# A change to a kernel

A Trainium2 kernel in raw Bass. Each change is traced through the code before it is run; then its result is given, and at the end why.

## The kernel

This version passes the check below. Parts that the changes do not touch are left out, as marked.

~~~python
from contextlib import ExitStack
import concourse.bass as bass
import numpy as np
from concourse import mybir
F32 = mybir.dt.float32
F32R = mybir.dt.float32r
ACT = mybir.ActivationFunctionType
ALU = mybir.AluOpType
AX = mybir.AxisListType
P = 128
EPS = 1e-5
ROPE_BASE = 10000.0
MATS = "qkvo"
KC = 4
T = 2
LAG = 8
# ... lines 17 to 22 stand in the diff
    places = {}
    def put(place, *step):
        places.setdefault(place, []).append(step)
    def weight_rows(place, rows, gap, lead):
        for n, row in enumerate(rows):
            put(place + gap * n - lead, "w_load", *row)
            put(place + gap * n, "w_high", *row)
            put(place + gap * n + LOW, "w_low", *row)
    def layer_rows(layer, m):
        return [(layer, m, c) for c in range(KC)]
    def spread(first, count, units):
        last = {}
        for n, unit in enumerate(units):
            place = first + n * count // len(units)
            put(place, *unit)
            last[unit[:4]] = place
        return last
    def project(m, i, t):
        return [("project", m, i, t, c) for c in range(KC)]
    def turns(last):
        for step, place in last.items():
# ... lines 44 to 51 left out
    for i in range(-1, N):
# ... lines 53 to 69 left out
        if ahead < N:
# ... lines 71 to 87 left out
            if ahead < N - 1:
                turns(spread(p + 52, 14, q))
        if i >= 1:
            put(p + (14 if i == N - 1 else 20), "res_load", i - 1)
            spread(p + 36, 9, [("project", "o", i - 1, t, c) for cs in (range(KC - 1), (KC - 1,)) for t in range(T) for c in cs])
            put(p + 47, "store", i - 1)
# ... lines 94 to 100 stand in the diff
                    put(p + begins[c], "early", c, j)
        if i == B - 2:
            weight_rows(p + 6, layer_rows(1, "k"), 3, 8)
            weight_rows(p + 19, layer_rows(1, "q"), 3, 8)
            weight_rows(p + 31, layer_rows(1, "v"), 3, 8)
        if i == B:
            weight_rows(p + 48, layer_rows(1, "o"), 3, 8)
        if i == N - 2:
# ... lines 109 to 124 stand in the diff
        put(4 * c + 4 + LOW, "w_low", *row)
    yield ("warm", WARM_START)
    yield ("pick",)
# ... lines 128 to 131 left out
    for row in rows["k"]:
        yield ("w_load", *row)
    for row in rows["q"]:
# ... lines 135 to 140 left out
    def split(m, cs, after=None):
# ... lines 142 to 147 left out
        for kind in ("rope_high", "rope_low", "spill"):
# ... lines 149 to 155 left out
    for half in range(2):
        yield ("turn_x", 0, half)
    for half in range(2):
# ... lines 159 to 162 left out
    for row in rows["v"]:
# ... lines 164 to 168 left out
    yield from (step for step in early if step[0] in ("stats", "norm"))
    yield from project("q", 0, 0)
    yield from (step for step in early if step[0] == "scale")
# ... lines 172 to 175 left out
    yield from (step for step in early if step[0] in turns_of_x)
# ... lines 177 to 182 left out
    for place in sorted(place for place in places if place < 0):
        yield from places.pop(place)
    for t in range(T):
        yield from project("v", 0, t)
    HEADS = 16 * N
    for n in range(HEADS + LAG + 6):
        for part in range(3):
            if part == 0 and n < HEADS:
# ... lines 191 to 196 stand in the diff
    for t in range(T):
        yield ("project", "o", N - 1, t, KC - 1)
    yield ("store", N - 1)
def block_kernel(nc, x, condT, ctxT, lnT, lnb, attnT, w1T, b1, w2T, b2, cos, sin, pick, ident_in, x1, x2, out):
    B, L, D = x.shape
    H = 2 * pick.shape[1]
    HD = D // H
    HALF = HD // 2
    F = b1.shape[1] * P
    HG = H // 2
    FC = F // P
    ROWS = 3 * HD
    OH = 4
    MROWS = ROWS + 2 * OH
    N_ITEMS = 2 * B
    order = list(stage_order(B))
    kinds = {}
    nth = {}
    for step in order:
        kinds[step[0]] = kinds.get(step[0], 0) + 1
        nth[step] = kinds[step[0]]
    products, raw_turn = {}, {}
    for step in order:
        if step[0] == "project" and step[4] == KC - 1:
            products[step[1:4]] = len(products) + 1
    ropes = {}
# ... lines 223 to 231 left out
    NW = 4
    slot_loads, turn = [0] * NW, 0
    for step in order:
# ... lines 235 to 244 left out
    for step in order:
        if step in raw_turn:
# ... lines 247 to 250 left out
    for step in order:
        if step[0] == "turn_x":
            bank_users.append(step)
        elif (step[0] == "project" and step[4] == 0) or step[0] in ("mod", "mod_turn", "early"):
# ... lines 255 to 263 stand in the diff
            return whole.enter_context(nc.semaphore(name))
        def keep(name, shape, dt=F32):
            return whole.enter_context(nc.sbuf_tensor(name, shape, dt))
        ident = keep("ident", [P, P])
        gb = keep("gb", [P, 3, 2 * KC, B])
        neg_half = keep("neg_half", [P, 4])
        w_hi, w_lo = (keep(f"w_{part}", [P, 4 * KC, D], F32R) for part in ("hi", "lo"))
# ... lines 271 to 273 left out
        x_out, b1_in = sem("x_out"), sem("b1_in")
# ... lines 275 to 284 left out
        w_split = sem("w_split")
        with ExitStack() as stage:
            def sb(name, shape, dt=F32):
                return stage.enter_context(nc.sbuf_tensor(name, shape, dt))
            w_raw = sb("w_raw", [P, NW, D])
            ln_b = sb("ln_b", [P, 3, 2 * KC])
# ... lines 291 to 297 stand in the diff
            rstd_in = sb("rstd_in", [P, T])
            rstd = sb("rstd", [P, T])
            xT = sb("xT", [P, KC, L])
            (x_hi, ctx_hi), (x_lo, ctx_lo) = ([both[:, n, :, :] for n in range(2)] for both in (xx_hi, xx_lo))
            rope_c = [sb(f"rope_c{n}", [P, 2, L]) for n in range(2)]
            rope_s = sb("rope_s", [P, 2, L])
            NT = 2
            rot_hi, rot_lo = (sb(f"rot_{part}", [P, NT, 2, L], F32R) for part in ("hi", "lo"))
            NG = 3
            qT = sb("qT", [MROWS, NG, HG, L], F32R)
            kT = sb("kT", [MROWS, NG, HG, L], F32R)
# ... lines 309 to 334 stand in the diff
            spilled = {m: [sem(f"spilled_{m}{t}") for t in range(T)] for m in "qk"}
            stack_in = {m: [sem(f"stack_{m}{n}") for n in range(2)] for m in "qk"}
            STACKS = {"q": 2, "k": 3}
            mod_done, mod_turned, x_turned, product_done, scores_done, max_turned, weigh_done, mix_done, rows_used = (
# ... lines 339 to 357 stand in the diff
                return w[:, row, :].rearrange("p (s h d) -> p h s d", s=2, d=HALF)
            def bank(step):
                return bank_turn[step] % NB
            def bank_left(step):
# ... lines 362 to 364 left out
                old = bank_users[n]
# ... lines 366 to 376 left out
                if old[0] == "early":
                    return early_kept, nth[old]
                return mod_summed, nth[old]
            def score_bank(step):
                return score_turn[step] % NS
            def scores_left(step):
                n = score_turn[step] - NS
# ... lines 384 to 390 stand in the diff
                if i < B and i % 2 == 0 or B <= i < N_ITEMS and m in "kv" or i == N_ITEMS + 1:
                    return ctx_hi, ctx_lo
                return x_hi, x_lo
            def x_users(i):
                before = i - 2 if i < B or i > N_ITEMS else i - 1
                readers = "qkv" if before < B else "q" if i <= N_ITEMS else "kv"
                return max(products[m, before, t] for m in readers for t in range(T))
            def raw_row(layer, m, c):
# ... lines 399 to 401 left out
                return w_raw[:, slot, :], raw_in[slot], 16 * loads
            def raw_left(step):
                old = raw_before[step]
                if old is None:
                    return None
                if old[0] == "w_load":
                    return w_split, nth["w_low", *old[1:]]
# ... lines 409 to 415 stand in the diff
                return x_low_done, nth["x_low", i, half]
            def last_use(m, layer, c):
                return nth["project", m, layer * B + B - 1, 1, c]
            def rot_free(n):
                m, i, t = list(ropes)[n - 1 - NT]
                return spilled[m][t], 32 * (i + 1)
            def attention_tensor(eng):
                for step in order:
# ... lines 424 to 434 left out
                    elif kind == "mod":
# ... lines 436 to 439 left out
                        for c in range(KC):
                            if n:
                                slot, loads = raw_turn["mod_load", n, h, c]
                                eng.wait_ge(raw_in[slot], 16 * loads)
                                row = w_raw[:, slot, :]
                            else:
                                eng.wait_ge(first_in[h][c // 2], 16)
                                row = first_mods[h][c]
# ... lines 448 to 477 left out
                    elif kind == "project":
# ... lines 479 to 485 left out
                        for j, (a, w) in enumerate(((hi, w_hi), (hi, w_lo), (lo, w_hi))):
                            if m in "vo":
                                ins = eng.matmul(ps_g[:, b, :], a[:, c, t * P:(t + 1) * P], w[:, row, :],
                                                 start=c == 0 and j == 0, stop=c == KC - 1 and j == 2)
                                continue
                            for s in range(2):
                                ins = eng.matmul(ps_g[:, b, s * L:(s + 1) * L], w[:, row, (T * s + t) * P:(T * s + t + 1) * P], a[:, c, :],
                                                 start=c == 0 and j == 0 and s == 0, stop=c == KC - 1 and j == 2, skip_group_check=True)
                        ins.then_inc(product_done if c == KC - 1 else rows_used, 1)
                    elif kind == "scores":
                        n = step[1]
                        G, j = divmod(n, HG)
                        if j == 0:
                            for m in "kq":
                                eng.wait_ge(stack_in[m][G % 2], 16 * STACKS[m] * (G // 2 + 1))
                        for t in range(T):
                            ins = eng.matmul(ps_s[:, score_bank(step), t * L:(t + 1) * L], qT[0:ROWS, G % NG, j, t * P:(t + 1) * P],
                                             kT[0:ROWS, G % NG, j, :], start=True, stop=True)
                        ins.then_inc(scores_done, 1)
                    elif kind == "max_turn":
                        G, half = step[1:]
                        eng.wait_ge(max_split, nth[step])
                        if G == 0:
                            eng.wait_ge(parts_cleared, 1)
                        for t in range(T):
                            ins = eng.transpose(ps_s[0:MROWS, score_bank(step), t * P:(t + 1) * P],
                                                max_parts[:, t, :], ident[:, :])
                        ins.then_inc(max_turned, 1)
# ... lines 514 to 521 stand in the diff
                            ins = eng.matmul(ps_s[:, score_bank(step), t * L:(t + 1) * L], kT[:, G % NG, j, t * P:(t + 1) * P],
# ... lines 523 to 547 stand in the diff
                    eng.dma_start(pick_sb[ROWS + s * OH:ROWS + (s + 1) * OH, :], pick[0:OH, 0:OH]).then_inc(small_in["pick"], 16)
                eng.dma_start(ident[:, :], ident_in).then_inc(small_in["ident"], 16)
                eng.dma_start(ln_b[:, :, :], lnb).then_inc(small_in["lnb"], 16)
                for step in order:
                    kind = step[0]
                    if kind == "w_high":
                        layer, m, c = step[1:]
                        raw, loaded, value = raw_row(layer, m, c)
                        row = m if layer == "ffn" else MATS.index(m) * KC + c
# ... lines 557 to 565 left out
                        eng.activation(by_halves(w_hi, row, m), raw, ACT.Copy).then_inc(w_hi_done, 1)
                    elif kind == "mod_copy":
                        n, h = step[1:]
                        eng.wait_ge(mod_done, nth[step])
                        if h:
                            eng.wait_ge(mod_turned, nth[step] - 1)
# ... lines 572 to 588 stand in the diff
                            ins = eng.activation(xT[:, k, :], ps_g[:, bank(step), c * L:(c + 1) * L], ACT.Identity,
                                                 bias=gb[:, layer, KC + k, b:b + 1], scale=gb[:, layer, k, b:b + 1])
                        ins.then_inc(x_full, 1)
                    elif kind == "x_high":
                        i, half = step[1:]
                        eng.wait_ge(x_full, nth[step])
# ... lines 595 to 597 left out
                        eng.activation(sides("q", i)[0][:, ks, :], xT[:, ks, :], ACT.Copy).then_inc(x_hi_done, 1)
                    elif kind == "ctx_split":
# ... lines 600 to 603 left out
                        for half in range(2):
                            ks = slice(2 * half, 2 * half + 2)
                            eng.activation(ctx_hi[:, ks, :], xT[:, ks, :], ACT.Copy).then_inc(ctx_hi_done, 1)
                    elif kind == "project" and step[1] == "v" and step[4] == KC - 1:
                        i, t = step[2:4]
                        eng.wait_ge(product_done, products["v", i, t])
                        if i >= NV and t == 0:
                            eng.wait_ge(mix_done, KC * (i - NV + 1))
                        eng.activation(v_sb[i % NV][:, t, :], ps_g[:, bank(("project", "v", i, t, 0)), :],
                                       ACT.Copy).then_inc(v_done, 1)
                    elif kind == "rope_high":
                        n = ropes[step[1:]]
                        eng.wait_ge(rope_added, n)
                        if n > NT:
                            eng.wait_ge(*rot_free(n))
                        eng.activation(rot_hi[:, n % NT, :, :], rope_c[n % 2][:, :, :], ACT.Copy).then_inc(rot_hi_done, 1)
                    elif kind == "max_copy":
                        G, half = step[1:]
                        step = ("max_turn", G, half)
# ... lines 623 to 653 stand in the diff
                eng.memset(neg_half[:, :], -0.5).then_inc(constants_set, 1)
                eng.memset(cond_sb[:, KC * B:(KC + 1) * B], 0.0).then_inc(cond_padded, 1)
                for step in order:
# ... lines 657 to 693 left out
                    elif kind == "w_low":
                        layer, m, c = step[1:]
                        raw = raw_row(layer, m, c)[0]
                        row = m if layer == "ffn" else MATS.index(m) * KC + c
# ... lines 698 to 700 left out
                    elif kind == "pick":
                        eng.wait_ge(small_in["pick"], 2 * 16)
                        for r in range(NG):
                            for half in range(2):
                                eng.tensor_copy(kT[ROWS:MROWS, r, OH * half:OH * (half + 1), :],
                                                pick_sb[ROWS:MROWS, :].unsqueeze(2).broadcast_to([2 * OH, OH, L])).then_inc(picked, 1)
                    elif kind == "project" and step[1] in "qk" and step[4] == KC - 1:
# ... lines 708 to 710 left out
                        if n == 1:
                            eng.wait_ge(small_in["cos"], 16)
                            eng.wait_ge(small_in["sin"], 16)
                        eng.wait_ge(product_done, products[m, i, t])
                        if n > 2:
                            eng.wait_ge(rot_lo_done, n - 2)
                        pair = ps_g[:, b, :].rearrange("p (s l) -> p s l", s=2)
                        eng.tensor_tensor(rope_c[n % 2][:, :, :], pair, cos_sb[:, :].unsqueeze(1).broadcast_to([P, 2, L]),
# ... lines 719 to 725 stand in the diff
                        if t == 0:
                            eng.wait_ge(res_in, 16 * (i + 1))
                        eng.tensor_tensor(res[:, t, :], ps_g[:, bank(("project", "o", i, t, 0)), :], res[:, t, :],
                                          ALU.add).then_inc(res_added, 1)
                    elif kind == "early":
# ... lines 731 to 743 stand in the diff
                        eng.wait_ge(scores_done, n + 1)
                        if j == 0 and G >= 2:
                            eng.wait_ge(max_split, 2 * (G - 1))
                        eng.tensor_reduce(neg_max[G % 2][:, :, j], ps_s[:, score_bank(step), :].rearrange("p (t l) -> p t l", l=L),
                                          AX.X, ALU.max, negate=True).then_inc(max_done, 1)
                    elif kind == "max_split":
                        G, half = step[1:]
# ... lines 751 to 768 stand in the diff
                    if kind == "norm":
                        i = step[1]
                        eng.wait_ge(norm_var, i + 1)
                        if i:
                            eng.wait_ge(x_normed, T * i)
                        eng.tensor_tensor(rstd[:, :], rstd_in[:, :], neg_half[:, 0:T], ALU.pow).then_inc(rstd_done, 1)
                    elif kind == "x_low":
                        i, half = step[1:]
                        ks = slice(2 * half, 2 * half + 2)
                        eng.wait_ge(x_hi_done, nth["turn_x", i, half])
                        hi, lo = sides("q", i)
                        eng.tensor_tensor(lo[:, ks, :], xT[:, ks, :], hi[:, ks, :].bitcast(F32), ALU.subtract).then_inc(x_low_done, 1)
                    elif kind == "ctx_split":
                        i = step[1]
                        for half in range(2):
                            ks = slice(2 * half, 2 * half + 2)
# ... lines 785 to 807 stand in the diff
                    if i:
                        eng.wait_ge(x_turned, nth["turn_x", i - 1, 1])
                    if layer:
                        eng.wait_ge(x_out, 16 * (i - B + 1))
                    eng.dma_start(xn[:, :, :], (x, x1, x2)[layer][b].rearrange("(t p) d -> p t d", p=P)).then_inc(x_in, 16)
                eng.dma_start(cond_sb[:, 0:KC * B].rearrange("p (c b) -> p c b", b=B), condT.rearrange("(c p) b -> p c b", p=P)).then_inc(small_in["cond"], 16)
                for step in order:
# ... lines 815 to 817 left out
                    elif kind == "turn_x" and step[2] == 1 and step[1] + 1 < N_ITEMS + 2:
                        load_x(step[1] + 1)
                    elif kind == "mod_load":
                        n, h, c = step[1:]
# ... lines 822 to 828 stand in the diff
                        if left := raw_left(step):
                            eng.wait_ge(*left)
                        eng.dma_start(w_raw[:, slot, :], source[:, c, :]).then_inc(raw_in[slot], 16)
                    elif kind == "first_load":
                        layer, m, c = step[1:]
                        eng.dma_start(first_q[c], attnT[layer, MATS.index(m), c * P:(c + 1) * P, :]).then_inc(first_q_in[c], 16)
                    elif kind == "w_load":
                        layer, m, c = step[1:]
# ... lines 837 to 839 left out
                        if layer == "ffn":
                            eng.dma_start(hidden_view(m, w_raw[:, slot, :]), hidden_row(m)).then_inc(raw_in[slot], 16)
                        else:
                            eng.dma_start(w_raw[:, slot, :],
                                          attnT[layer, MATS.index(m), c * P:(c + 1) * P, :]).then_inc(raw_in[slot], 16)
# ... lines 845 to 895 left out
        with ExitStack() as stage:
            def sb(name, shape, dt=F32):
                return stage.enter_context(nc.sbuf_tensor(name, shape, dt))
# ... lines 899 to 901 left out
            PER = U // L
            PAIRS = FC // 2
            W_PLACE = {1: 0, 2: 1, 4: 2, 5: 3, 6: 4, 7: 5, 3: 6}
            X_PLACE = {n: n - 1 for n in range(1, 8)}
# ... lines 906 to 908 left out
            X_ORDER = (1, 2, 3, 7, 5, 6, 4)
# ... lines 910 to 913 left out
            NR = 4
# ... lines 915 to 934 left out
            ps_y = stage.enter_context(nc.psum_tensor("ps_y", [P, UT, 512], F32))
            ps_h = stage.enter_context(nc.psum_tensor("ps_h", [P, 4, 512], F32))
# ... lines 937 to 1017 left out
            def bank(p, n):
                return BANK[n] if n in BANK else 3 * (p % 2)
# ... lines 1020 to 1338 left out
            def hidden_sync(eng):
# ... lines 1340 to 1371 left out
                for step in hidden:
# ... lines 1373 to 1380 left out
                    elif step[0] == "down" and step[2] == FC - 1:
                        u = step[1]
                        for j in range(PER):
                            into, rows = res if j == 0 else f_more, out[u * PER + j].rearrange("(t p) d -> p t d", p=P)
# ... lines 1385 to 1388 left out
                            for t in range(T):
                                eng.wait_ge(y_added, UT * u + j * T + t + 1)
                                eng.dma_start(rows[:, t, :], into[:, t, :]).then_inc(f_out[j], 16)
# ... lines 1392 to 1400 left out
                block.vector(hidden_vector)
                block.gpsimd(hidden_gpsimd)
                block.sync(hidden_sync)
# ... lines 1404 to 1412 stand in the diff
    import concourse.bacc as bacc
    from concourse.bass_utils import run_bass_kernel_spmd
    a = {n: np.asarray(v) for n, v in locals().items() if n not in ("bacc", "run_bass_kernel_spmd")}
    B, L, D = a["x"].shape
    half = 16
    cos, sin = rope_tables(L, half)
# ... lines 1419 to 1423 left out
    arrays = {
# ... lines 1425 to 1436 left out
        "pick": np.tile(np.eye(D // (2 * half) // 2, dtype=np.float32), (2, 1)),
# ... lines 1438 to 1441 left out
    ins = [nc.dram_tensor(f"in_{n}", v.shape, mybir.dt.from_np(v.dtype), kind="ExternalInput").ap() for n, v in arrays.items()]
# ... lines 1443 to 1447 left out
~~~

## The check

Each version is built for the chip and then run in the instruction-level simulator with its race detector on. The run must end, and the outputs must be finite and agree with the reference within bounds. A version can fail by a data race, a semaphore race, a deadlock, NaN or inf, wrong values, a read of memory that it has not written, or a refusal by the build. The simulator fills memory that was never written with NaN and refuses most reads of bytes that still belong to an earlier tile.

## Change 1, to the kernel above

~~~diff
--- before.py
+++ after.py
@@ -17,6 +17,7 @@
 WARM_START, WARM_X = 14, 14
 LOW = 5
 EARLY = 8
+BY_ACT = 2
 NE = 3
 def stage_order(B):
     N = 2 * B
@@ -94,7 +95,7 @@
         if i == N - 1:
             put(p + 52, "res_load", i)
             for c in range(KC - 1):
-                spread(p + (58, 66, 78)[c], 6, [("project", "o", i, t, c) for t in range(T)])
+                spread(p + (58, 66, 83)[c], 6, [("project", "o", i, t, c) for t in range(T)])
         if i == N - 1:
             for j, begins in enumerate(((28, 31, 34), (49, 56, 86))):
                 for c in range(NE):
@@ -109,16 +110,17 @@
             weight_rows(p + 45, [("ffn", k, 0) for k in (0, 2, 4, 1, 3, 5, 6, 7)], 5, 15)
     for G in range(2 * N):
         for half in range(2):
-            put(24 * G + 12 * half + 10, "max_split", G, half)
+            put(24 * G + 12 * half + 12, "log", G, half)
+            put(24 * G + 12 * half + 13, "max_split", G, half)
             put(24 * G + 12 * half + 19, "max_turn", G, half)
             put(24 * G + 12 * half + 20, "max_copy", G, half)
         if G:
             put(24 * G - 20, "stack", "k", G)
             put(24 * G - 17, "stack", "q", G)
-    for quad in range(4 * N):
-        place = 3 * (4 * quad + LAG + 5) + 2
-        for n, kind in enumerate(("mix", "invert", "divide", "o_split", "o_low")):
-            put(place + 2 * n, kind, quad)
+    for G in range(2 * N):
+        place = 3 * (8 * G + LAG + 9) + 2
+        for n, kind in enumerate(("mix", "o_split", "o_low")):
+            put(place + 2 * n, kind, G)
     rows = {m: layer_rows(0, m) for m in MATS}
     for c, row in enumerate(rows["o"]):
         put(4 * c + 4, "w_high", *row)
@@ -191,6 +193,8 @@
                 yield ("scores", n)
             if part == 1 and n >= LAG and n - LAG < HEADS:
                 yield ("weigh", n - LAG)
+            if part == 2 and n < HEADS:
+                yield ("total", n)
             for step in places.pop(3 * n + part, ()):
                 yield step
     assert not places, places
@@ -255,9 +259,9 @@
             bank_users.append(step)
     bank_turn = {step: n for n, step in enumerate(bank_users)}
     NB = 3
-    score_users = [step for step in order if step[0] in ("scores", "weigh", "max_turn")]
+    score_users = [step for step in order if step[0] in ("scores", "weigh", "max_turn", "mix")]
     score_turn = {step: n for n, step in enumerate(score_users)}
-    NS = 4
+    NS = 5
     with ExitStack() as whole:
         turned = {m: nc.dram_tensor(f"{m}_turned", (2, D, 2, L), F32, kind="Internal").ap() for m in "qk"}
         def sem(name):
@@ -291,7 +295,7 @@
             cond_sb = sb("cond_sb", [P, (KC + 1) * B])
             cos_sb = sb("cos_sb", [P, L])
             pick_sb = sb("pick_sb", [P, OH])
-            sin_sb = sb("sin_sb", [P, 2, L])
+            sin_sb = sb("sin_sb", [P, L])
             xn = sb("xn", [P, T, D])
             stats = sb("stats", [P, T, 6])
             mv = sb("mv", [P, T, 2])
@@ -309,26 +313,24 @@
             NV = 3
             v_sb = [sb(f"v_sb{n}", [P, T, D]) if n == (N_ITEMS - 1) % NV else v_kept[(N_ITEMS - 2 - n) % NV == 0] for n in range(NV)]
             neg_max = [sb(f"neg_max{n}", [P, T, HG]) for n in range(2)]
+            total = [sb(f"total{n}", [P, T, HG]) for n in range(2)]
+            log_sb = [sb(f"log_sb{n}", [P, T, OH]) for n in range(2)]
+            shift = sb("shift", [P, T, OH])
             max_parts = sb("max_parts", [P, T, MROWS])
-            NP = 6
+            NP = 10
             prob = sb("prob", [P, NP, T, L])
-            sums_sb = sb("sums_sb", [P, NP, L])
-            ones = sb("ones", [P, HD])
-            o_sb = sb("o_sb", [P, L])
             o_hi = sb("o_hi", [P, KC, L], F32R)
             o_lo = sb("o_lo", [P, KC, L], F32R)
             def psum(name, n):
                 return stage.enter_context(nc.psum_tensor(name, [P, n, 512], F32))
             ps_s = psum("ps_s", NS)
             ps_g = psum("ps_g", NB)
-            ps_o = psum("ps_o", 1)
-            prob_row, sums_row = prob.rearrange("p n t l -> p (n t l)"), sums_sb.rearrange("p n l -> p (n l)")
-            first_mods = [[prob_row[:, c * D:(c + 1) * D] for c in range(KC)],
-                          [prob_row[:, (KC + c) * D:(KC + c + 1) * D] for c in range(2)] + [sums_row[:, c * D:(c + 1) * D] for c in range(2)]]
+            prob_row = prob.rearrange("p n t l -> p (n t l)")
+            first_mods = [[prob_row[:, (KC * h + c) * D:(KC * h + c + 1) * D] for c in range(KC)] for h in range(2)]
             first_in = [[sem(f"first_mod_in{h}{part}") for part in range(2)] for h in range(2)]
             first_q = [v_sb[1 + c // 2][:, c % 2, :] for c in range(KC)]
             first_q_in = [sem(f"first_q_in{c}") for c in range(KC)]
-            mod_parts = [sums_row[:, 2 * D:3 * D], w_raw[:, 0, :], w_raw[:, 0, :]]
+            mod_parts = [prob_row[:, 2 * KC * D:(2 * KC + 1) * D], w_raw[:, 0, :], w_raw[:, 0, :]]
             small_in = {name: sem(f"{name}_in") for name in ("cond", "lnb", "ident", "pick", "cos", "sin")}
             x_in, res_in, ctx_in = (sem(n) for n in ("x_in", "res_in", "ctx_in"))
             raw_in = [sem(f"raw_in{n}") for n in range(NW)]
@@ -339,19 +341,19 @@
                 sem(n) for n in ("mod_done", "mod_turned", "x_turned", "product_done", "scores_done",
                                  "max_turned", "weigh_done", "mix_done", "rows_used"))
             mod_copied = sem("mod_copied")
-            w_hi_done, x_full, x_hi_done, ctx_hi_done, rot_hi_done, v_done, maxes_copied, exp_done, log_done, den_inverted, o_hi_done = (
+            w_hi_done, x_full, x_hi_done, ctx_hi_done, rot_hi_done, v_done, maxes_copied, exp_done, total_done, log_done, o_hi_done = (
                 sem(n) for n in ("w_hi_done", "x_full", "x_hi_done", "ctx_hi_done", "rot_hi_done", "v_done",
-                                 "maxes_copied", "exp_done", "log_done", "den_inverted", "o_hi_done"))
+                                 "maxes_copied", "exp_done", "total_done", "log_done", "o_hi_done"))
             parts_cleared = sem("parts_cleared")
             cond_padded = sem("cond_padded")
             early_done, early_kept = sem("early_done"), sem("early_kept")
             constants_set, picked, mod_summed, mod_added, norm_stats, norm_means, norm_var, x_normed, x_low_done, ctx_low_done = (
                 sem(n) for n in ("constants_set", "picked", "mod_summed", "mod_added", "norm_stats", "norm_means", "norm_var",
                                  "x_normed", "x_low_done", "ctx_low_done"))
-            cos_done, rope_taken, rot_lo_done, max_done, max_hi_done, max_split, o_divided, o_lo_done, res_added = (
-                sem(n) for n in ("cos_done", "rope_taken", "rot_lo_done", "max_done", "max_hi_done",
-                                 "max_split", "o_divided", "o_lo_done", "res_added"))
-            rstd_done, rope_added, ones_set, halves_added = (sem(n) for n in ("rstd_done", "rope_added", "ones_set", "halves_added"))
+            cos_done, rope_taken, max_done, shift_done, max_hi_done, max_split, o_lo_done, res_added = (
+                sem(n) for n in ("cos_done", "rope_taken", "max_done", "shift_done", "max_hi_done",
+                                 "max_split", "o_lo_done", "res_added"))
+            rstd_done, rope_added, rot_lo_done, maxes_spread = (sem(n) for n in ("rstd_done", "rope_added", "rot_lo_done", "maxes_spread"))
             def by_halves(w, row, m):
                 if m not in ("q", "k"):
                     return w[:, row, :]
@@ -384,7 +386,7 @@
                 if n < 0:
                     return None
                 old = score_users[n]
-                return {"scores": max_done, "weigh": exp_done, "max_turn": maxes_copied}[old[0]], nth[old]
+                return {"scores": total_done, "weigh": exp_done, "max_turn": maxes_copied, "mix": o_lo_done}[old[0]], nth[old]
             def sides(m, i):
                 if m == "o":
                     return o_hi, o_lo
@@ -409,7 +411,7 @@
                 return mod_turned, nth["mod_turn", *old[1:3]]
             def x_ready(m, i, c):
                 if m == "o":
-                    return o_lo_done, KC * i + c + 1
+                    return o_lo_done, 2 * i + c // 2 + 1
                 half = c // 2
                 if m in "kv" and i >= B:
                     return ctx_low_done, 2 * (i - B) + half + 1
@@ -514,8 +516,8 @@
                     elif kind == "weigh":
                         n = step[1]
                         G, j = divmod(n, HG)
-                        if j % OH == 0:
-                            eng.wait_ge(maxes_copied, nth["max_turn", G, j // OH])
+                        if j % OH < 2:
+                            eng.wait_ge(maxes_spread if j % OH else maxes_copied, nth["max_turn", G, j // OH])
                         if n == 0:
                             eng.wait_ge(picked, 2 * NG)
                         for t in range(T):
@@ -523,25 +525,21 @@
                                              qT[:, G % NG, j, :], start=True, stop=True)
                         ins.then_inc(weigh_done, 1)
                     elif kind == "mix":
-                        quad = step[1]
-                        i, c = divmod(quad, KC)
-                        eng.wait_ge(exp_done, OH * (quad + 1))
-                        if c == 0:
+                        G = step[1]
+                        i, g = divmod(G, 2)
+                        b = score_bank(step)
+                        eng.wait_ge(exp_done, HG * (G + 1))
+                        if g == 0:
                             eng.wait_ge(v_done, values[i, 1])
-                        if quad:
-                            eng.wait_ge(o_divided, quad)
-                        for k in range(T):
-                            for j in range(OH):
-                                ins = eng.matmul(ps_o[j * HD:(j + 1) * HD, 0, 0:L],
-                                                 v_sb[i % NV][:, k, c * P + j * HD:c * P + (j + 1) * HD],
-                                                 prob[:, (OH * quad + j) % NP, k, :], start=k == 0, stop=k == T - 1)
-                        if quad == 0:
-                            eng.wait_ge(ones_set, 1)
-                        eng.wait_ge(halves_added, OH * (quad + 1))
-                        for j in range(OH):
-                            ins = eng.matmul(ps_o[j * HD:(j + 1) * HD, 0, L:2 * L], ones[:, :],
-                                             sums_sb[:, (OH * quad + j) % NP, :], start=True, stop=True)
-                        ins.then_inc(mix_done, 1)
+                        for c in (2 * g, 2 * g + 1):
+                            cols = slice((c % 2) * L, (c % 2 + 1) * L)
+                            for k in range(T):
+                                for j in range(OH):
+                                    n = OH * (KC * i + c) + j
+                                    ins = eng.matmul(ps_s[j * HD:(j + 1) * HD, b, cols],
+                                                     v_sb[i % NV][:, k, c * P + j * HD:c * P + (j + 1) * HD],
+                                                     prob[:, n % NP, k, :], start=k == 0, stop=k == T - 1)
+                            ins.then_inc(mix_done, 1)
             def attention_scalar(eng):
                 eng.preload_act_table_set("natural_log_exp_and_others")
                 for s in range(2):
@@ -572,17 +570,16 @@
                         eng.activation(mod_parts[n], ps_g[:, bank(("mod", n, h)), :], ACT.Copy).then_inc(mod_copied, 1)
                         if n == 0 and h == 0:
                             eng.dma_start(cos_sb[:, :], cos).then_inc(small_in["cos"], 16)
-                            eng.dma_start(sin_sb[:, :, :], sin).then_inc(small_in["sin"], 16)
+                            eng.dma_start(sin_sb[:, :], sin).then_inc(small_in["sin"], 16)
                     elif kind == "turn_x":
                         i, half = step[1:]
                         layer, b = divmod(i, B)
+                        if i >= BY_ACT:
+                            continue
                         if half == 0:
                             eng.wait_ge(mod_added, nth["mod_add", layer, 1])
                         if i and half == 0:
-                            if i < B or i >= N_ITEMS:
-                                eng.wait_ge(x_low_done, nth["x_low", i - 1, 1])
-                            else:
-                                eng.wait_ge(ctx_low_done, 2 * (i - B + 1))
+                            eng.wait_ge(x_low_done, nth["x_low", i - 1, 1])
                         eng.wait_ge(x_turned, nth[step])
                         for c in range(2):
                             k = 2 * half + c
@@ -623,31 +620,40 @@
                         eng.wait_ge(max_turned, nth[step])
                         if G >= NG:
                             eng.wait_ge(weigh_done, HG * (G - NG) + OH * (half + 1))
-                        eng.activation(qT[ROWS:MROWS, G % NG, OH * half:OH * (half + 1), :],
-                                       ps_s[ROWS:MROWS, score_bank(step), 0:L].unsqueeze(1).broadcast_to([2 * OH, OH, L]),
+                        eng.activation(qT[ROWS:MROWS, G % NG, OH * half, :], ps_s[ROWS:MROWS, score_bank(step), 0:L],
                                        ACT.Copy).then_inc(maxes_copied, 1)
+                    elif kind == "total":
+                        n = step[1]
+                        G, j = divmod(n, HG)
+                        eng.wait_ge(max_done, n + 1)
+                        if j == 0 and G >= 2:
+                            eng.wait_ge(log_done, 2 * (G - 1))
+                        scores = ps_s[:, score_bank(("scores", n)), :]
+                        for t in range(T):
+                            ins = eng.activation(scores[:, t * L:(t + 1) * L], scores[:, t * L:(t + 1) * L], ACT.Exp,
+                                                 bias=neg_max[G % 2][:, t, j:j + 1], accum_out=total[G % 2][:, t, j:j + 1])
+                        ins.then_inc(total_done, 1)
+                    elif kind == "log":
+                        G, half = step[1:]
+                        eng.wait_ge(total_done, HG * G + OH * (half + 1))
+                        if nth[step] > 2:
+                            eng.wait_ge(shift_done, nth[step] - 2)
+                        eng.activation(log_sb[half][:, :, :], total[G % 2][:, :, OH * half:OH * (half + 1)], ACT.Ln).then_inc(log_done, 1)
                     elif kind == "weigh":
                         n = step[1]
                         eng.wait_ge(weigh_done, n + 1)
                         if n >= NP:
                             eng.wait_ge(mix_done, (n - NP) // OH + 1)
-                        eng.activation(prob[:, n % NP, :, :].rearrange("p t l -> p (t l)"), ps_s[:, score_bank(step), :], ACT.Exp,
-                                       scale=HD ** -0.5).then_inc(exp_done, 1)
-                    elif kind == "invert":
-                        quad = step[1]
-                        eng.wait_ge(mix_done, quad + 1)
-                        if quad:
-                            eng.wait_ge(o_lo_done, quad)
-                        eng.activation(o_sb[:, :], ps_o[:, 0, L:2 * L], ACT.Ln).then_inc(log_done, 1)
-                        eng.wait_ge(log_done, quad + 1)
-                        eng.activation(o_sb[:, :], o_sb[:, :], ACT.Exp, scale=-1.0).then_inc(den_inverted, 1)
+                        eng.activation(prob[:, n % NP, :, :].rearrange("p t l -> p (t l)"), ps_s[:, score_bank(step), :],
+                                       ACT.Exp).then_inc(exp_done, 1)
                     elif kind == "o_split":
-                        quad = step[1]
-                        i, c = divmod(quad, KC)
-                        eng.wait_ge(o_divided, quad + 1)
-                        if i and c == 0:
+                        G = step[1]
+                        i, g = divmod(G, 2)
+                        eng.wait_ge(mix_done, 2 * (G + 1))
+                        if i and g == 0:
                             eng.wait_ge(product_done, products["o", i - 1, 1])
-                        eng.activation(o_hi[:, c, :], o_sb[:, :], ACT.Copy).then_inc(o_hi_done, 1)
+                        eng.activation(o_hi[:, 2 * g:2 * g + 2, :], ps_s[:, score_bank(("mix", G)), :].rearrange("p (c l) -> p c l", l=L),
+                                       ACT.Copy).then_inc(o_hi_done, 1)
                 eng.preload_act_table_set("gelu_and_others")
             def attention_vector(eng):
                 eng.memset(max_parts[:, :, 0:ROWS], 0.0).then_inc(parts_cleared, 1)
@@ -719,7 +725,8 @@
                                           ALU.mult).then_inc(cos_done, 1)
                         if n > 1:
                             eng.wait_ge(rope_added, n - 1)
-                        eng.tensor_tensor(rope_s[:, :, :], pair[:, ::-1, :], sin_sb[:, :, :], ALU.mult).then_inc(rope_taken, 1)
+                        eng.tensor_tensor(rope_s[:, :, :], pair[:, ::-1, :], sin_sb[:, :].unsqueeze(1).broadcast_to([P, 2, L]),
+                                          ALU.mult).then_inc(rope_taken, 1)
                     elif kind == "project" and step[1] == "o" and step[4] == KC - 1:
                         i, t = step[2:4]
                         eng.wait_ge(product_done, products["o", i, t])
@@ -731,13 +738,6 @@
                         c, j = step[1:]
                         eng.wait_ge(early_done, nth[step])
                         eng.tensor_copy(early_hidden(c)[:, j * L:(j + 1) * L], ps_g[:, bank(step), 0:L]).then_inc(early_kept, 1)
-                    elif kind == "rope_low":
-                        n = ropes[step[1:]]
-                        if n > NT:
-                            eng.wait_ge(*rot_free(n))
-                        eng.wait_ge(rot_hi_done, n)
-                        eng.tensor_tensor(rot_lo[:, n % NT, :, :], rope_c[n % 2][:, :, :],
-                                          rot_hi[:, n % NT, :, :].bitcast(F32), ALU.subtract).then_inc(rot_lo_done, 1)
                     elif kind == "scores":
                         n = step[1]
                         G, j = divmod(n, HG)
@@ -751,18 +751,42 @@
                         eng.wait_ge(max_done, HG * G + OH * (half + 1))
                         if nth[step] > 1:
                             eng.wait_ge(max_turned, nth[step] - 1)
+                        eng.wait_ge(log_done, nth[step])
                         mine = neg_max[G % 2][:, :, OH * half:OH * (half + 1)]
-                        eng.tensor_reduce(max_parts[:, :, ROWS:ROWS + OH].bitcast(F32R), mine.unsqueeze(3), AX.X,
+                        eng.tensor_tensor(shift[:, :, :], mine, log_sb[half][:, :, :], ALU.subtract).then_inc(shift_done, 1)
+                        eng.wait_ge(shift_done, nth[step])
+                        eng.tensor_reduce(max_parts[:, :, ROWS:ROWS + OH].bitcast(F32R), shift[:, :, :].unsqueeze(3), AX.X,
                                           ALU.max).then_inc(max_hi_done, 1)
                         eng.wait_ge(max_hi_done, nth[step])
-                        eng.tensor_tensor(max_parts[:, :, ROWS + OH:MROWS], mine, max_parts[:, :, ROWS:ROWS + OH],
+                        eng.tensor_tensor(max_parts[:, :, ROWS + OH:MROWS], shift[:, :, :], max_parts[:, :, ROWS:ROWS + OH],
                                           ALU.subtract).then_inc(max_split, 1)
-                    elif kind == "divide":
-                        quad = step[1]
-                        eng.wait_ge(den_inverted, quad + 1)
-                        eng.tensor_tensor(o_sb[:, :], ps_o[:, 0, 0:L], o_sb[:, :], ALU.mult).then_inc(o_divided, 1)
+                    elif kind == "o_low":
+                        G = step[1]
+                        eng.wait_ge(o_hi_done, G + 1)
+                        chunks = slice(2 * (G % 2), 2 * (G % 2) + 2)
+                        eng.tensor_tensor(o_lo[:, chunks, :], ps_s[:, score_bank(("mix", G)), :].rearrange("p (c l) -> p c l", l=L),
+                                          o_hi[:, chunks, :].bitcast(F32), ALU.subtract).then_inc(o_lo_done, 1)
+                    elif kind == "turn_x" and step[1] >= BY_ACT:
+                        i, half = step[1:]
+                        layer, b = divmod(i, B)
+                        if half == 0:
+                            eng.wait_ge(mod_added, nth["mod_add", layer, 1])
+                            if i < B or i >= N_ITEMS:
+                                eng.wait_ge(x_low_done, nth["x_low", i - 1, 1])
+                            else:
+                                eng.wait_ge(ctx_low_done, 2 * (i - B + 1))
+                        eng.wait_ge(x_turned, nth[step])
+                        for c in range(2):
+                            k = 2 * half + c
+                            ins = eng.tensor_scalar(xT[:, k, :], ps_g[:, bank(step), c * L:(c + 1) * L],
+                                                    gb[:, layer, k, b:b + 1], gb[:, layer, KC + k, b:b + 1], ALU.mult, ALU.add)
+                        ins.then_inc(x_full, 1)
+                    elif kind == "max_copy":
+                        G, half = step[1:]
+                        eng.wait_ge(maxes_copied, nth[step])
+                        rows = qT[ROWS:MROWS, G % NG, OH * half:OH * (half + 1), :]
+                        eng.tensor_copy(rows[:, 1:OH, :], rows[:, 0:1, :].broadcast_to([2 * OH, OH - 1, L])).then_inc(maxes_spread, 1)
             def attention_gpsimd(eng):
-                eng.memset(ones[:, :], 1.0).then_inc(ones_set, 1)
                 eng.wait_ge(constants_set, 1)
                 for step in order:
                     kind = step[0]
@@ -785,23 +809,19 @@
                             eng.wait_ge(ctx_hi_done, 2 * (i - B) + half + 1)
                             eng.tensor_tensor(ctx_lo[:, ks, :], xT[:, ks, :], ctx_hi[:, ks, :].bitcast(F32),
                                               ALU.subtract).then_inc(ctx_low_done, 1)
-                    elif kind == "o_low":
-                        quad = step[1]
-                        eng.wait_ge(o_hi_done, quad + 1)
-                        eng.tensor_tensor(o_lo[:, quad % KC, :], o_sb[:, :], o_hi[:, quad % KC, :].bitcast(F32),
-                                          ALU.subtract).then_inc(o_lo_done, 1)
                     elif kind == "project" and step[1] in "qk" and step[4] == KC - 1:
                         n = ropes[step[1:4]]
                         eng.wait_ge(cos_done, n)
                         eng.wait_ge(rope_taken, n)
-                        eng.tensor_tensor(rope_c[n % 2][:, :, :], rope_c[n % 2][:, :, :], rope_s[:, :, :], ALU.add).then_inc(rope_added, 1)
-                    elif kind == "weigh":
-                        n = step[1]
-                        eng.wait_ge(exp_done, n + 1)
-                        if n >= NP:
-                            eng.wait_ge(mix_done, (n - NP) // OH + 1)
-                        eng.tensor_tensor(sums_sb[:, n % NP, :], prob[:, n % NP, 0, :], prob[:, n % NP, 1, :],
-                                          ALU.add).then_inc(halves_added, 1)
+                        eng.tensor_tensor(rope_c[n % 2][:, 0, :], rope_c[n % 2][:, 0, :], rope_s[:, 0, :], ALU.subtract)
+                        eng.tensor_tensor(rope_c[n % 2][:, 1, :], rope_c[n % 2][:, 1, :], rope_s[:, 1, :], ALU.add).then_inc(rope_added, 1)
+                    elif kind == "rope_low":
+                        n = ropes[step[1:]]
+                        if n > NT:
+                            eng.wait_ge(*rot_free(n))
+                        eng.wait_ge(rot_hi_done, n)
+                        eng.tensor_tensor(rot_lo[:, n % NT, :, :], rope_c[n % 2][:, :, :],
+                                          rot_hi[:, n % NT, :, :].bitcast(F32), ALU.subtract).then_inc(rot_lo_done, 1)
             def attention_sync(eng):
                 def load_x(i):
                     layer, b = divmod(i, B)
@@ -822,7 +842,7 @@
                         source = lnT[n, :, h * D:(h + 1) * D].rearrange("(c p) d -> p c d", p=P)
                         if n == 0:
                             for part in range(2):
-                                row = prob_row[:, 2 * (2 * h + part) * D:2 * (2 * h + part + 1) * D] if 2 * h + part < 3 else sums_row[:, 0:2 * D]
+                                row = prob_row[:, 2 * (2 * h + part) * D:2 * (2 * h + part + 1) * D]
                                 eng.dma_start(row.rearrange("p (c d) -> p c d", d=D), source[:, 2 * part:2 * part + 2, :]).then_inc(first_in[h][part], 16)
                             continue
                         slot = raw_turn[step][0]
@@ -1404,9 +1424,8 @@
 def rope_tables(length, half):
     inv_freq = (1.0 / np.float32(ROPE_BASE) ** (np.arange(half, dtype=np.float32) / np.float32(half))).astype(np.float32)
     ang = np.arange(length, dtype=np.float32)[None, :] * np.tile(inv_freq, P // half)[:, None]
-    cos = np.cos(ang).astype(np.float32)
-    sin = np.sin(ang).astype(np.float32)
-    return cos, np.stack([-sin, sin], 1)
+    by = (2 * half) ** -0.25
+    return (np.cos(ang) * by).astype(np.float32), (np.sin(ang) * by).astype(np.float32)
 def kernel(x, cond_1024, ctx_1024, L0_xcond_ln1_w, L0_xcond_ln1_b, L0_xcond_ln2_w, L0_xcond_ln2_b,
            L0_xcond_ln3_w, L0_xcond_ln3_b, L0_xcond_qkv_w, L0_xcond_sa_out_w, L0_xcond_q_w, L0_xcond_k_w,
            L0_xcond_v_w, L0_xcond_ca_out_w, L0_xcond_ffn_w1, L0_xcond_ffn_b1, L0_xcond_ffn_w2, L0_xcond_ffn_b2):
~~~

### Trace

1. Hunks in order.
 - `BY_ACT = 2`: new constant.
 - Last item's `o` chunk 2 moves from p+78 to p+83.
 - Places for `log`, `max_split`, `mix`, `o_split`, `o_low`; the last three are now per G instead of per quad.
 - New `total` step at part 2.
 - `mix` joins `score_users`; `NS` 4 to 5.
 - `sin_sb` shrinks to [P, L].
 - Buffers: `total`, `log_sb`, `shift` in; `sums_sb`, `ones`, `o_sb`, `ps_o` out; `NP` 6 to 10; first-mod views moved wholly into `prob`.
 - Semaphore lists, `scores_left`, `x_ready`.
 - PE: `weigh` waits, new `mix`.
 - ACT: `turn_x` only for i < 2, one-head `max_copy`, `total`, `log`, unscaled `weigh`, `o_split` from PSUM.
 - DVE: rope sin broadcast, `rope_low` out, `max_split` with `shift`, `o_low`, `turn_x` for i >= 2, spread of `max_copy`.
 - Pool: rope add in two, `rope_low` in, sums out.
 - Sync: `mod_load` views. Tables: scale 32^-0.25.

2. Schedule places. For G, scores stand at 24G..24G+21 and totals at 24G+2..24G+23. Half 0 needs totals to 24G+11 and `log` is at 24G+12; half 1 needs 24G+23 and `log` is at 24G+24. Then come `max_split` (13, 25), `max_turn` (19, 31), `max_copy` (20, 32), and `weigh` from 24G+25 and, for j=4, 24G+37. Every producer is earlier. `mix` is at 3(8G+17)+2 = 24G+53, after the last weigh at 24G+46; `o_split` 55, `o_low` 57. The last `o_low` is 48N+33, and the loop ends at place 48N+41, so `assert not places` holds; chunk 2 ends at 48(N-1)+86, also inside.

3. PSUM space: 5 + 3 banks = 8 x 2 KiB, the full 16 KiB per partition; before it was 4+3+1. SBUF with L=256, D=512: prob +8192; sums -6144, ones -128, o_sb -1024, sin -1024, total +128, log +64, shift +32: +96 bytes. The whole total cannot be formed from the printed lines; growth is tiny.

4. Does the five-bank rotation deadlock around `mix`? In places relative to 24(G+2): mix 5, scores 6, weigh 7, max_turn 7 (24(G+1)+31), scores 9, weigh 10. The fifth user after mix is the weigh at 10; mix's bank is released by `"mix": o_lo_done`, whose step is at 9, popped after the scores of that place. So the release is earlier in the order, by one place. Scores release at +2, max_turn at +1, weigh in its own step, all earlier than a fifth successor. No cycle.

5. Is the release value right? `nth[("mix", G)]` is G+1 and `o_lo_done` rises once per G. `total_done` rises once per n, `nth[scores n]` = n+1. The lines where PE calls `scores_left` are left out; neither printed `scores` nor `weigh` holds its own call, so the call sits there for all. Whether it names kinds cannot be seen.

6. `mix` itself. G=0: waits `exp_done` 8; c=0,1 write columns 0..255 and 256..511 of one bank at partitions 32j. Each c finishes k=0,1 before the next. The start of c=1 clears bits of the bank and quadrant, but by the Trainium skill's PSUM page only bits, not data, and chunk 0 no longer accumulates. `mix_done` rises twice per G, so per quad as before: the wait `KC * (i - NV + 1)` for `v_sb` still fits.

7. `prob` ring. weigh n=10 takes slot 0 and waits `mix_done` 1; its step is at 55, mix 0 at 53. n=14 needs 2, also mix 0. n=18 needs 3, mix 1 at 77, weigh 18 at 79. Last G likewise. Mix reads `n % NP` for n=8G..8G+7, eight of ten slots. Closed by `(n - NP) // OH + 1`.

8. First mods: `(KC * h + c) * D` gives rows 0..7; loads give rows 2(2h+part), two rows each: the same rows. `mod_parts[0]` is row 8 of 10. Slots 0..8 are next written by exp, after `weigh_done`, behind the early PE reads since matmuls complete in order.

9. `total`: ACT rewrites the scores in PSUM in place, fp32, after `max_done` n+1, so DVE's read of that bank is over. `accum_out` and `bias` are [P,1] slices. `total[G%2]` reuse waits `log_done` 2(G-1), exactly both logs of G-2. `neg_max[G%2]` reuse waits `max_split` 2(G-1); is ACT's read of it covered? `max_split` now waits `log_done`, which waits `total_done`. Covered.

10. `max_split`: `nth` of log and max_split are both 2G+half+1. `log_sb[half]` reuse waits `shift_done` nth-2, the same half's previous use. `shift` is single: the next write follows `max_turned` nth-1, and that transpose follows the previous `max_split`. Read-after-write of `shift` has `wait_ge(shift_done, nth[step])`. Total is at least about 1, so Ln is safe.

11. Spread: ACT writes head 0 of the half after the old weighs (`weigh_done`); DVE waits `maxes_copied` and copies to heads 1..3, inc `maxes_spread`. PE waits copied at j%4=0 and spread at j%4=1; later heads follow in PE order. DVE reads and writes disjoint heads at partition 96, one input. Fine.

12. Normalisation: rows 96..103 now carry -max - log(total), hi and lo, picked by `pick`; exp then gives normalised weights, so `mix` needs no division. Both q and k use the tables, so 32^-0.25 twice gives 32^-0.5, matching the dropped `scale=HD ** -0.5`.

13. Rope: Pool does c0 - s0 and c1 + s1, which is what [-sin, sin] gave. The first add has no increment. The skill's GPSIMD page lets cores run apart, but each finishes its share of N before N+1, and completion needs all eight; both use the same partitions. So `rope_added` covers both. `rope_low` on Pool waits `rot_hi_done`, which ACT raises after `rope_added`; no PSUM operand. DVE's reuse still waits `rot_lo_done` n-2.

14. `turn_x` on two engines: may `x_full` increments mix? ACT gives 1..4. DVE's i=2 waits on `x_low_done` (or `ctx_low_done`) of what came before, and x_low(1,1) waits `x_hi_done`, behind x_high's `wait_ge(x_full, 4)`. Ordered, if B >= 2 as the dropped ctx branch for i=1 needs; when B=2, the link from x_low(1,1) to the ctx load is in lines left out. xT's former readers, ACT and Pool, are covered by the same wait. PSUM and [P,1] scalars are legal for `tensor_scalar`.

15. `o_split`/`o_low`: ACT waits `mix_done` 2(G+1) and, at g=0, the former `o` product at 48i+36..45, earlier than 48i+55. DVE waits `o_hi_done`, so the two never meet in the bank; one PSUM input. `x_ready` for c=3 asks 2i+2, at 48i+81; chunk 2 of the last item at 83 is after it, which explains the move. The `o` projections of ordinary items start at 48i+84.

16. Names: 11, 8 and 4 targets match 11, 8 and 4 strings; printed uses of `halves_added`, `ones_set`, `o_divided`, `den_inverted` are gone.

17. No fault follows from the printed lines. The riskiest access is `mix` taking a shared score bank; `"mix": o_lo_done` with `o_low` one place before the fifth successor closes it, subject to the unseen call in step 5. The forecast is a pass.

Verdict before the run: it passes the check (chance of passing: 83 in 100).

### Result

The version passed the check.

## Why change 1 passed

A near version failed with a data race:

~~~text
RaceCondition: Serialization hazard (Pool instruction with Q7 core 6 reading SBUF partitions 96-111 then Pool instruction with Q7 core 0 reading SBUF partitions 96-111): the earlier instruction is Pool instruction #36 and engine Pool is only synchronized with Pool instructions through #32 when the current instruction issues; two Q7 cores both reading, or both writing, the same 16 SBUF partitions at the same time can corrupt data and hang the Pool engine (seen on trn2 hardware). Make the Pool engine wait for the earlier instruction's completion before it issues the current one.
Earlier instruction:
[cut]
~~~

From that version to this one:

~~~diff
--- before.py
+++ after.py
@@ -782,4 +782,9 @@
                                                     gb[:, layer, k, b:b + 1], gb[:, layer, KC + k, b:b + 1], ALU.mult, ALU.add)
                         ins.then_inc(x_full, 1)
+                    elif kind == "max_copy":
+                        G, half = step[1:]
+                        eng.wait_ge(maxes_copied, nth[step])
+                        rows = qT[ROWS:MROWS, G % NG, OH * half:OH * (half + 1), :]
+                        eng.tensor_copy(rows[:, 1:OH, :], rows[:, 0:1, :].broadcast_to([2 * OH, OH - 1, L])).then_inc(maxes_spread, 1)
             def attention_gpsimd(eng):
                 eng.wait_ge(constants_set, 1)
@@ -818,9 +823,4 @@
                         eng.tensor_tensor(rot_lo[:, n % NT, :, :], rope_c[n % 2][:, :, :],
                                           rot_hi[:, n % NT, :, :].bitcast(F32), ALU.subtract).then_inc(rot_lo_done, 1)
-                    elif kind == "max_copy":
-                        G, half = step[1:]
-                        eng.wait_ge(maxes_copied, nth[step])
-                        rows = qT[ROWS:MROWS, G % NG, OH * half:OH * (half + 1), :]
-                        eng.tensor_copy(rows[:, 1:OH, :], rows[:, 0:1, :].broadcast_to([2 * OH, OH - 1, L])).then_inc(maxes_spread, 1)
             def attention_sync(eng):
                 def load_x(i):
~~~

The easy place to break is the spread of one maxima row to the other three heads. `rows` starts at partition `ROWS` = 96 and covers 96 to 103. In this version the copy stands in `attention_vector`, behind `eng.wait_ge(maxes_copied, nth[step])`, so no Pool core touches those rows for it.

The near version issued the same `eng.tensor_copy(rows[:, 1:OH, :], ...)` in `attention_gpsimd`. Its message names Q7 core 0 reading partitions 96-111 while core 6 may still be reading them for Pool instruction #36. Cores are counted from the operand's start partition. Core 0 therefore fits a copy starting at 96, and core 6 an instruction starting at partition 0. Only the engine of this copy differs between the two versions, so the copy is one of the pair. The other, #36, is likely a full-height Pool operation such as the rope arithmetic; the message as printed names neither line.

`maxes_copied` is raised by the Scalar engine, so it orders the data but not all of Pool's own earlier work: Pool was synchronized only through #32. The deciding rule is the message's: an earlier Pool instruction must finish before another core takes the same 16 partitions in the same way, both reading or both writing. The Trainium skill's GPSIMD page agrees that consecutive Pool instructions are no barrier between cores.

The printed Pool tensor operations here are full-height, as far as their shapes are printed, so each core keeps its partitions. No run on a chip is shown.

The trace in hindsight. The forecast was right. Step 11 came nearest: it placed the spread on the vector engine and checked its order with `maxes_copied` and `maxes_spread`, but did not say what moving it to Pool would break. Step 13 named the Pool rule, that cores run apart, and closed it for the rope adds because "both use the same partitions"; it was not applied to a partition-96 start. Step 17 ranked the shared score bank of `mix` as riskiest, not the place the near run exposed.

No step's conclusion is false. One number in step 15 is off: `spread(p + 36, 9, ...)` puts eight units at offsets 36 to 43, so the former `o` product ends at 48i+43, not 48i+45, still before 48i+55. Step 5 inferred the `scores_left` call from left-out lines, and step 14 left the B=2 link open; the simulator pass shows no fault from either in the case it ran, whose B is not printed, and says nothing of a chip.

To carry over. When a copy over a partition slice starting above 0 is added, check which engine issues it: on Pool, a wait on another engine's semaphore does not by itself order it after earlier full-height Pool work whose other cores use the same 16 partitions.
